# A change to a kernel

A Trainium2 kernel in raw Bass. Each change is traced through the code before it is run; then its result is given, and at the end why.

## The inputs

From the reference program:

~~~python
kernel_name = 'mk_flamingo_gated_d2_seqx_r8_715ac1'
~~~

The reference program's inputs, by name, type and shape:

~~~text
x: float32 [8, 128, 256]
ctx_2048: float32 [8, 128, 256]
g_xattn: float32 [2]
g_ffn: float32 [2]
L0_xattn_Wq: float32 [256, 256]
L0_xattn_bq: float32 [256]
L0_xattn_Wk: float32 [256, 256]
L0_xattn_bk: float32 [256]
L0_xattn_Wv: float32 [256, 256]
L0_xattn_bv: float32 [256]
L0_xattn_Wo: float32 [256, 256]
L0_xattn_bo: float32 [256]
L0_ffn_router_w: float32 [256, 8]
L0_ffn_gate_w: float32 [8, 256, 512]
L0_ffn_up_w: float32 [8, 256, 512]
L0_ffn_down_w: float32 [8, 512, 256]
L1_xattn_q_w: float32 [256, 256]
L1_xattn_q_b: float32 [256]
L1_xattn_k_w: float32 [256, 256]
L1_xattn_k_b: float32 [256]
L1_xattn_v_w: float32 [256, 256]
L1_xattn_v_b: float32 [256]
L1_xattn_k_img_w: float32 [256, 256]
L1_xattn_k_img_b: float32 [256]
L1_xattn_v_img_w: float32 [256, 256]
L1_xattn_v_img_b: float32 [256]
L1_xattn_o_w: float32 [256, 256]
L1_xattn_o_b: float32 [256]
L1_xattn_norm_q_w: float32 [256]
L1_xattn_norm_k_w: float32 [256]
L1_xattn_norm_k_img_w: float32 [256]
L1_ffn_ln1_w: float32 [256]
L1_ffn_ln2_w: float32 [256]
L1_ffn_wq: float32 [256, 2048]
L1_ffn_wk: float32 [256, 2048]
L1_ffn_wv: float32 [256, 2048]
L1_ffn_wo: float32 [2048, 256]
L1_ffn_gate_w: float32 [16, 256]
L1_ffn_eg_w: float32 [16, 176, 256]
L1_ffn_eu_w: float32 [16, 176, 256]
L1_ffn_ed_w: float32 [16, 256, 176]
L1_ffn_sg_w: float32 [352, 256]
L1_ffn_su_w: float32 [352, 256]
L1_ffn_sd_w: float32 [256, 352]
~~~

## The kernel

This version passes the check below. Parts that the changes do not touch are left out, as marked.

~~~python
from contextlib import ExitStack
import concourse.bass as bass
from concourse import mybir
F32 = mybir.dt.float32
F32R = mybir.dt.float32r
BF16 = mybir.dt.bfloat16
ALU = mybir.AluOpType
ACT = mybir.ActivationFunctionType
AX = mybir.AxisListType
B, S, D = 8, 128, 256
P = 128
T = B * S
C = D // P
XH, XD = 16, 16
AH, AD = 16, 128
E0, I0 = 8, 512
E1, I1, SI = 16, 176, 352
TOPK = 6
HALF = T // 2
# ... lines 20 to 22 left out
CTX = 4
SLOTS = T // P + E0 - 1
EW = 2 * C * I0 + I0 // P * D
SJ = -(-SI // P)
J1 = SJ + E1 * I1 // P
KEYS = [*range(B - CTX, B), *range(B - CTX)]
VEC = ["bv0", "bo0", "bk1", "bv1", "bo1", "nk1"]
COL = ["bk0", "bq0", "bq1", "nq1", "ln1", "ln2"]
class Chain:
    def __init__(self, eng, sem):
        self.eng, self.sem, self.base, self.n = eng, sem, 0, 0
    def link(self, ins):
        self.n += 1
        ins.then_inc(self.sem, 1)
        self.eng.wait_ge(self.sem, self.base + self.n)
# ... lines 38 to 40 left out
def after(eng, sem, n):
    if isinstance(n, int) and n <= 0:
        return
    eng.wait_ge(sem, n)
def build(nc, ctx_d, x_d, wx_d, vec_d, col_d, gate_d, rw0_d, rw1_d, moe0_d, moe1_d, attn_d, attnv_d, out_d):
    stack = ExitStack()
    with stack:
        def sb(name, shape, dt=F32, where=None):
            return (where or stack).enter_context(nc.sbuf_tensor(name, shape, dt))
        def sem(name):
            return stack.enter_context(nc.semaphore(name))
        PS = stack.enter_context(nc.psum_tensor("PS", [P, 8, 512], F32))
# ... lines 53 to 61 left out
        rank8 = sb("rank8", [P, E0])
        rw = sb("rw", [P, C, E0 + E1])
        tile_starts = sb("tile_starts", [P, B])
        upto = sb("upto", [P, E0, E0])
# ... lines 66 to 86 left out
        WE = sb("WE", [P, E0, EW], where=w0)
        FX = sb("FX", [P, B, D], where=w0)
        rT = sb("rT", [P, C, T], where=w0)
        class Xb:
            def __init__(m, n, where):
# ... lines 92 to 97 left out
                m.prob = [buf(f"prob{i}", XH, S) for i in range(2)]
                m.probT = buf("probT", XH, S)
                m.oT = buf("oT", 4, S)
                m.mx, m.rden, m.cx = buf("mx", XH), buf("rden", XH), buf("cx", XH, XD)
                if n == 0:
                    m.cT = [buf(f"cT{i}", C, S) for i in range(CTX)]
                    m.v17 = buf("v17", 3, XH, XD + 1)
                else:
                    m.sq = buf("sq", C, S)
        a = ExitStack()
# ... lines 108 to 121 stand in the diff
        route = sb("route", [P, B, E0], where=e)
        rexp = sb("rexp", [P, B, E0], where=e)
        hot = sb("hot", [P, B + 2, E0], where=e)
        sums_to = [sb(f"sums_to{n}", [P, 4 + B, E0], where=e) for n in (2, 4, 8)]
        rmax = sb("rmax", [P, B], where=e)
        rfirst = sb("rfirst", [P, B], where=e)
        place = sb("place", [P, B + 1, E0], where=e)
        more_than = sb("more_than", [P, E0, E0], where=e)
        tiles_of = sb("tiles_of", [P, E0], where=e)
        ends = sb("ends", [P, E0], where=e)
        starts = sb("starts", [P, E0], where=e)
        below = sb("below", [P, SLOTS, E0], where=e)
        posf = sb("posf", [P, B], where=e)
        pos = sb("pos", [P, B], mybir.dt.uint32, e)
        exf = sb("exf", [P, SLOTS], where=e)
# ... lines 137 to 142 stand in the diff
        tT = sb("tT", [P, C, T], where=l1)
        tTh = sb("tTh", [P, C, T], F32R, l1)
        tTl = sb("tTl", [P, C, T], F32R, l1)
        Z = sb("Z", [P, B, D], where=l1)
        araw = [sb(f"araw{i}", [P, 3 * D], where=l1) for i in range(2)]
        ah = [sb(f"ah{i}", [P, 3 * D], F32R, l1) for i in range(2)]
        al = [sb(f"al{i}", [P, 3 * D], F32R, l1) for i in range(2)]
        avraw = sb("avraw", [P, C, 2 * AD], where=l1)
        avh = sb("avh", [P, C, 2 * AD], F32R, l1)
        avl = sb("avl", [P, C, 2 * AD], F32R, l1)
# ... lines 153 to 201 left out
        class Xs:
            def __init__(s, n):
# ... lines 204 to 214 left out
                s.ctx_in = [sem(f"x{n}_ctx_in{i}") for i in range(CTX)]
        class f1:
# ... lines 217 to 233 left out
            w_in = [sem(f"f1_w_in{i}") for i in range(2)]
# ... lines 235 to 237 left out
            g_done = sem("f1_g_done")
            u_done = sem("f1_u_done")
# ... lines 240 to 247 left out
            tile_out = sem("f1_tile_out")
        xs = [Xs(0), Xs(1)]
        class Es:
            n_done, n_last, lg_done, ex_done, hot_done, place_done, pos_done = (
                sem("e_" + k) for k in ("n_done", "n_last", "lg_done", "ex_done", "hot_done", "place_done", "pos_done"))
            w_in, zero_in, scattered, ctx_in = (sem("e_" + k) for k in ("w_in", "zero_in", "scattered", "ctx_in"))
            gathered = [sem(f"e_gathered{b}") for b in range(B)]
            kv_done, kv_free, kms_done, krs_done = (sem("e_" + k) for k in ("kv_done", "kv_free", "kms_done", "krs_done"))
            k1_ready, kt_done, kt_free = (sem("e_" + k) for k in ("k1_ready", "kt_done", "kt_free"))
            xs_in = [sem("e_xs_in0"), sem("e_xs_in1")]
# ... lines 258 to 263 stand in the diff
        n_done, n_last, thi_done = (sem("n_" + k) for k in ("n_done", "n_last", "thi_done"))
        aw_in = [sem("aw_in0"), sem("aw_in1")]
        av_in, av_split = sem("av_in"), sem("av_split")
        aw_split, ring_done, ring_act, ring_dve, ahi_done = (
            sem(k) for k in ("aw_split", "ring_done", "ring_act", "ring_dve", "ahi_done"))
        masked, aexp_done, norm_done, wo_done = (sem(k) for k in ("masked", "aexp_done", "norm_done", "wo_done"))
        block = stack.enter_context(nc.Block())
        def pool_wait(pool, sm_, n):
            after(pool, sm_, n)
            if not isinstance(n, int):
                pool.sem_inc(pool_turns, 1)
        def barrier(eng, k):
            eng.drain().then_inc(phase_end, 1)
            eng.wait_ge(phase_end, 5 * k)
# ... lines 278 to 311 left out
        def head_product(pe, h, par, which, half, si, cs=range(C)):
# ... lines 313 to 326 left out
        def router_product(b):
            for c in range(C):
                m = nc.tensor.matmul(PS[:, 2, b * E0:(b + 1) * E0], rT[:, c, b * S:(b + 1) * S], rw[:, c, 0:E0], start=(c == 0), stop=(c == C - 1))
            return m
        def xattn_pe(pe, L):
            s, m_ = xs[L], xbs[L]
            half_of = {"K": (0, 0), "VQ"[1 - L]: (0, D), "VQ"[L]: (1, 0), "O": (1, D)}
            def weights(name, c, a0, a1):
                half, w0 = half_of[name]
                return WX[L][:, half, c, w0 + a0:w0 + a1]
# ... lines 337 to 352 left out
            def columns(name, b, src):
                out = bank(name, b)
                for o in range(C):
                    for c in range(C):
                        m = nc.tensor.matmul(out[:, o * P:(o + 1) * P], weights(name, c, o * P, (o + 1) * P), src[:, c, :], start=(c == 0), stop=(c == C - 1))
                m.then_inc(s.turn_done, 1)
            def rows(name, b, src):
                out = bank(name, b)
                for c in range(C):
                    m = nc.tensor.matmul(out[:, 0:D], src[:, c, :], weights(name, c, 0, D), start=(c == 0), stop=(c == C - 1))
                m.then_inc(s.turn_done, 1)
            def keys(b):
                pe.wait_ge(s.ctx_in[b % CTX], 16 * (b // CTX + 1))
                if b == 0:
                    pe.wait_ge(wx_in[0][0], 16)
                columns("K", b, m_.cT[b % CTX])
            def queries(b):
                read("xT", b)
                columns("Q", b, m_.xT)
# ... lines 372 to 421 left out
            def routed_turn(b):
                if b < MOST:
                    pe.wait_ge(Es.n_done, b + 1)
                else:
                    pe.wait_ge(Es.n_last, b - MOST + 1)
                rows_to_columns("F", b, FX[:, b, :])
            def input_turn(b):
                if b < MOST:
                    pe.wait_ge(n_done, b + 1)
                else:
                    pe.wait_ge(n_last, b - MOST + 1)
                rows_to_columns("F", b, FX[:, b, :])
            if L == 0:
# ... lines 435 to 437 left out
                for n in steps():
# ... lines 439 to 463 left out
                    if has(n + 2) and n not in (-2, 0):
                        rows("V", n + 2, m_.cT[(n + 2) % CTX])
# ... lines 466 to 532 left out
        def split_lo(lo, src, hi):
            return nc.vector.tensor_tensor(lo, src, hi.bitcast(F32), ALU.subtract)
        def xattn_act(act, L):
# ... lines 536 to 539 left out
            def copy(name, b, dst, n):
                nc.scalar.activation(dst, turn(name, b)[:, 0:n], ACT.Copy).then_inc(s.act_free, 1)
            def columns(name, b, dst):
                copy(name, b, dst[:, :, :].rearrange("p c s -> p (c s)"), D)
# ... lines 544 to 569 left out
            if L:
                for b in range(2):
                    act.wait_ge(Es.kt_free, KEYS.index(b) + 1)
                    for odd in range(2):
                        m = nc.scalar.activation(m_.k2T[b][:, :, odd, :], K1[:, b, :].rearrange("p (c s) -> p c s", c=C), ACT.Copy, scale=pair_rows[:, odd:odd + 1])
                    m.then_inc(s.keys_done, 1)
                key_columns(act, MOST, B)
# ... lines 577 to 579 left out
            def routed(b):
                nc.scalar.activation(rT[:, :, b * S:(b + 1) * S], turn("F", b)[:, 0:D].rearrange("p (c s) -> p c s", c=C), ACT.Copy).then_inc(s.act_free, 1)
            if L == 0:
                for n in steps():
# ... lines 584 to 587 left out
                    if has(n - 1):
                        columns("cxT", n - 1, m_.cxT)
# ... lines 590 to 609 left out
                    if n == -1:
                        columns("xT", 2, m_.xT)
# ... lines 612 to 614 left out
                    if has(n + 3) and n != -1:
                        columns("xT", n + 3, m_.xT)
                return
            for n in steps():
                if has(n + 2):
                    queries(n + 2)
                if has(n - 1):
                    columns("cxT", n - 1, m_.cxT)
# ... lines 623 to 625 left out
                if has(n + 3):
                    columns("xT", n + 3, m_.xT)
# ... lines 628 to 641 left out
        EARLY, MOST, FIRST = B // 2, B - 2, 2
        X_PARTS = [(0, FIRST), (FIRST, EARLY), (EARLY, B)]
        POWERS = [("ln1", 0, FIRST), ("ln1", FIRST, EARLY), *(("ln1", b, b + 1) for b in range(EARLY, B)), ("ln2", 0, EARLY), ("ln2", EARLY, MOST), ("ln2", MOST, MOST + 1), ("ln2", MOST + 1, B), ("ln3", 0, FIRST), ("ln3", FIRST, EARLY), ("ln3", EARLY, B),
                  ("ln4", 0, B)]
        INPUTS = [(0, 2), (2, 4), (4, MOST), (MOST, MOST + 1), (MOST + 1, B)]
# ... lines 647 to 665 left out
        def input_rows(eng, b):
            eng.wait_ge(in_power_done, 1 + [b0 <= b < b1 for b0, b1 in INPUTS].index(True))
            eng_ = nc.gpsimd if b < MOST else nc.vector
            eng_.tensor_scalar(FX[:, b, :], X[:, b, :], mv[:, b, 0:1], in_rstd[:, b:b + 1], ALU.subtract, ALU.mult).then_inc(n_done if b < MOST else n_last, 1)
        def input_high(act, b):
            act.wait_ge(xs[1].turn_done, turn_no[1]["F", b] + 1)
            for c in range(C):
                m = nc.scalar.activation(tTh[:, c, b * S:(b + 1) * S], turn_bank(1, "F", b)[:, c * P:(c + 1) * P], ACT.Copy, scale=col("ln1", c))
            m.then_inc(thi_done, 1)
        def input_low(dve, b):
            dve.wait_ge(thi_done, b + 1)
            for c in range(C):
                m = nc.vector.scalar_tensor_tensor(out=tTl[:, c, b * S:(b + 1) * S], in0=turn_bank(1, "F", b)[:, c * P:(c + 1) * P], scalar=col("ln1", c),
                                                   in1=tTh[:, c, b * S:(b + 1) * S].bitcast(F32), op0=ALU.mult, op1=ALU.subtract)
# ... lines 680 to 685 left out
        def ln_scale(out, src, b, eng=None):
            return (eng or nc.vector).tensor_scalar(out, src, mv[:, b, 0:1], rstd[:, b:b + 1], ALU.subtract, ALU.mult)
        def xattn_dve(dve, L, ch, rest_of_rows=None):
# ... lines 689 to 695 left out
            def softmax(b, g):
# ... lines 697 to 700 left out
                nc.vector.tensor_tensor(m_.prob[b % 2][:, 8 * g:8 * g + 8, :], sc, m8.unsqueeze(2).broadcast_to([P, 8, S]), ALU.subtract).then_inc(s.sub_done, 1)
# ... lines 702 to 707 left out
            def output(b):
# ... lines 709 to 716 left out
                elif L == 0 and b in (EARLY - 1, MOST - 1, MOST, B - 1):
# ... lines 718 to 721 left out
            if L == 0:
                for n in steps():
# ... lines 724 to 737 left out
                    if n == B - 1:
                        moments(ch, MOST, MOST + 1)
# ... lines 740 to 743 left out
                    if n == MOST - 1:
                        moments(ch, 0, EARLY)
                    if n == MOST:
                        moments(ch, EARLY, MOST)
                    if n == B - 1:
                        routed_row(MOST)
                moments(ch, MOST + 1, B)
                routed_row(B - 1)
                return
            for n in steps():
# ... lines 754 to 765 left out
                if n == B - 1:
                    input_rows(dve, MOST)
# ... lines 768 to 779 left out
        def routing_constants():
            for e in range(E0):
# ... lines 782 to 787 left out
            for e in range(E0):
                nc.gpsimd.memset(rank8[:, e:e + 1], float(E0 - e))
        def xattn_pool(pool, L):
# ... lines 791 to 822 left out
            for n in range(B):
# ... lines 824 to 836 left out
                if not L and n in (EARLY, MOST):
                    b0 = n // MOST * EARLY
# ... lines 839 to 849 left out
        def xattn_sp(sp):
            s = xs[0]
            def load(b):
                if b >= CTX:
                    sp.wait_ge(s.turn_done, turn_no[0]["V", b - CTX] + 1)
                sp.dma_start(xb0.cT[b % CTX][:, :, :], ctx_d[b]).then_inc(s.ctx_in[b % CTX], 16)
            def expert_weights(e):
                sp.dma_start(WE[:, e, :], moe0_d[e]).then_inc(Es.w_in, 16)
            def weights(i, half):
                sp.dma_start(WX[i][:, half, :, :], wx_d[i, half]).then_inc(wx_in[i][half], 16)
# ... lines 860 to 865 left out
            weights(0, 0)
            sp.dma_start(gates[:, :], gate_d.partition_broadcast(P)).then_inc(gate_in, 16)
            rows(1)
            weights(0, 1)
# ... lines 870 to 874 left out
            sp.dma_start(rw[:, :, 0:E0], rw0_d).then_inc(late_in, 16)
            sp.dma_start(rw[:, :, E0:E0 + E1], rw1_d).then_inc(late_in, 16)
            sp.dma_start(vecs[:, 2:, :].rearrange("p a d -> p (a d)"), vec_d[2 * D:].partition_broadcast(P)).then_inc(late_in, 16)
            for half in range(2):
                weights(1, half)
            for b in range(CTX, B):
                expert_weights(2 * (b - CTX))
                load(b)
                expert_weights(2 * (b - CTX) + 1)
# ... lines 884 to 887 left out
        def loop_tiles(eng, body, j0=0, last=0):
# ... lines 889 to 891 left out
            with eng.Fori(0, n - last) as i:
# ... lines 893 to 908 left out
        def moe_pe(pe):
            s = f1
            pe.wait_ge(late_in, 48)
            def logits():
                pe.wait_ge(s.t_done, 2 * C)
                for c in range(C):
                    for g in range(4):
                        m = nc.tensor.matmul(PS[32 * g:32 * g + E1, 3, 0:2 * S], rw[:, c, E0:], tT[:, c, 2 * S * g:2 * S * (g + 1)], start=(c == 0), stop=(c == C - 1))
# ... lines 917 to 935 left out
            def product(u, half, par, mat, opening=False):
                after(pe, (s.silu_done, s.a_done)[mat], u)
                t0 = half * HALF
                for c in range(C):
                    if opening:
                        pe.wait_ge(s.tlo, c + 1)
                    w0 = mat * D + c * P
                    m = three(pe, PS[:, mat, :], wh[par][:, w0:w0 + P], wl[par][:, w0:w0 + P],
                              tTh[:, c, t0:t0 + HALF], tTl[:, c, t0:t0 + HALF], c == 0, c == C - 1)
                m.then_inc((s.g_done, s.u_done)[mat], 1)
# ... lines 946 to 975 left out
            def tile(j, par, cnt):
                pe.wait_ge(s.w_split, 4 * j + 2)
                for half in range(2):
                    u = 2 * j + half
                    for mat in range(2):
                        if not (is_first(j) and half == 0):
                            product(u, half, par, mat)
                        if is_first(j) and half and mat == 0:
                            logits_back()
                    if half and is_last_tile(j):
                        sums_in_rows(0)
                        down_in_rows(u - 1, 0, par, 4 * j + 4)
                    elif half:
                        down(u - 1, 0, par, 4 * j + 4)
                    elif not is_first(j):
                        down(u - 1, 1, 1 - par, 4 * j)
                if isinstance(j, int) and j == SJ - 2:
                    pe.wait_ge(s.cw_done, 1)
                    for b in range(B):
                        m = nc.tensor.transpose(PS[0:E1, 2 + b // 4, b % 4 * S:(b % 4 + 1) * S], cw[:, b, :], ident[:, :])
                    m.then_inc(s.ct_done, 1)
# ... lines 997 to 999 left out
        def moe_act(act):
# ... lines 1001 to 1007 left out
            for half in range(2):
                for c in range(C):
                    act.wait_ge(s.t_done, C * half + c + 1)
                    nc.scalar.activation(tTh[:, c, half * HALF:(half + 1) * HALF], tT[:, c, half * HALF:(half + 1) * HALF], ACT.Copy).then_inc(s.thi, 1)
            def tile(j, par, cnt):
                for half in range(2):
                    if is_first(j) and half:
                        act.wait_ge(s.lg_out, 1)
                        nc.scalar.activation(pr[:, :, :], lg[:, :, :], ACT.Exp).then_inc(s.ex_done, 1)
                    u = 2 * j + half
                    act.wait_ge(s.g_done, u + 1)
                    after(act, s.a_done, u - 1)
                    nc.scalar.activation(act_s[half][:, :], PS[:, 0, :], ACT.Silu).then_inc(s.silu_done, 1)
                    if is_first(j) and half == 0:
                        act.wait_ge(s.lgt_done, 1)
                        nc.scalar.activation(lgT[:, :], PS[:, 3, 0:2 * S], ACT.Copy).then_inc(s.lgt_ready, 1)
                    if is_last_tile(j):
                        act.wait_ge(s.d_done, u - 1)
                        for c in range(C):
                            nc.scalar.activation(yT[:, c, half * HALF:(half + 1) * HALF], acc(half, c), ACT.Copy).then_inc(s.y_out, 1)
                    act.wait_ge(s.h_done, u + 1)
                    after(act, s.d_done, u - 1)
                    nc.scalar.activation(hhh[half][:, :], hh[half][:, :], ACT.Copy).then_inc(s.hi_done, 1)
                if isinstance(j, int) and j == SJ - 2:
                    act.wait_ge(s.ct_done, 1)
                    for half in range(2):
                        nc.scalar.activation(cwT[:, half * HALF:(half + 1) * HALF], PS[0:E1, 2 + half, :], ACT.Copy).then_inc(s.cwt_ready, 1)
            loop_tiles(act, tile, 0, 1)
        def moe_dve(dve, ch):
# ... lines 1037 to 1039 left out
            def unit(u, half, shared, loads=None):
                dve.wait_ge(s.u_done, u + 1)
# ... lines 1042 to 1053 left out
                split_lo(hhl[half][:, :], hh[half][:, :], hhh[half][:, :]).then_inc(s.lo_done, 1)
            def logits():
# ... lines 1056 to 1059 left out
                v.tensor_tensor(lg[:, :, :].rearrange("p (g k) e -> p g k e", k=2), scores, most.unsqueeze(3).broadcast_to([P, 4, 2, E1]), ALU.subtract).then_inc(s.lg_out, 1)
# ... lines 1061 to 1076 left out
            def weights():
                ch.link(v.tensor_reduce(red[:, :], wk[:, :, :], AX.X, ALU.add))
                ch.link(v.reciprocal(red[:, :], red[:, :]))
                v.tensor_tensor(cw[:, :, :], wk[:, :, :], wide(red[:, :]), ALU.mult).then_inc(s.cw_done, 1)
# ... lines 1081 to 1089 left out
            for half in range(2):
# ... lines 1091 to 1094 left out
                for c in range(C):
                    dve.wait_ge(s.thi, C * half + c + 1)
                    split_lo(tTl[:, c, cols_], tT[:, c, cols_], tTh[:, c, cols_]).then_inc(s.tlo, 1)
            for u, steps_ in enumerate(((logits,), (probabilities, largest), (chosen, weights), (), (), ())):
# ... lines 1099 to 1104 left out
        def moe_pool(pool):
            s = f1
            def split(j, par, a0, a1, k):
                nc.gpsimd.tensor_copy(wh[par][:, a0:a1], wraw[par][:, a0:a1]).then_inc(s.w_split, 1)
                pool_wait(pool, s.w_split, 4 * j + k + 1)
                nc.gpsimd.tensor_tensor(wl[par][:, a0:a1], wraw[par][:, a0:a1], wh[par][:, a0:a1].bitcast(F32), ALU.subtract).then_inc(s.w_split, 1)
            def tile(j, par, cnt):
                pool_wait(pool, s.w_in[par], 16 * cnt + 16)
                early = isinstance(j, int) and j < 2
                if not early:
                    pool_wait(pool, s.u_done, 2 * j - 2)
                split(j, par, 0, 2 * D, 0)
                if not early:
                    pool_wait(pool, s.d_done, 2 * j - 2)
                split(j, par, 2 * D, 3 * D, 2)
# ... lines 1120 to 1125 left out
        def moe_sp(sp):
            s = f1
            def weights(j):
                after(sp, s.w_split, 4 * j - 4)
                sp.dma_start(wraw[j % 2][:, :], moe1_d[j]).then_inc(s.w_in[j % 2], 16)
# ... lines 1131 to 1139 left out
            for j in range(SJ + 2):
                weights(j)
# ... lines 1142 to 1144 left out
            for r in range(J1 - SJ):
                token_weights(r)
                if r + SJ + 2 < J1:
                    weights(r + SJ + 2)
        def slots(eng, body):
            for j in range(3):
                body(j, j % 2, (j - 3) // 2 if j % 2 else (j - 4) // 2)
            pairs = (SLOTS - 5) // 2
            with eng.Fori(0, pairs) as i:
                body(2 * i + 3, 1, i)
                body(2 * i + 4, 0, i)
            for j in (SLOTS - 2, SLOTS - 1):
                body(j, j % 2, pairs)
        def is_last(j):
            return isinstance(j, int) and j == SLOTS - 1
        def is_first(j):
            return isinstance(j, int) and j == 0
        def is_second(j):
            return isinstance(j, int) and j == 1
        def tile_rows(d, j):
            return d.rearrange("(j p) n -> j p n", p=P)[bass.ds(j, 1), :, :].rearrange("a p n -> (a p) n")
        def ffn_pe(pe):
# ... lines 1167 to 1169 left out
            def keys_values(i):
                b = KEYS[i]
                after(pe, s.kv_free, 2 * i - 4 if i < MOST else 0)
                for c in range(C):
                    src = xb0.cT[b % CTX][:, c, :] if i < CTX else rT[:, c, b * S:(b + 1) * S]
                    m = nc.tensor.matmul(kv_bank(i), src, WX[1][:, 0, c, :], start=(c == 0), stop=(c == C - 1))
                m.then_inc(s.kv_done, 1)
# ... lines 1177 to 1179 left out
            keys_values(0)
            fill(2, 0)
            pe.wait_ge(s.hot_done, 1)
            pl = PS[:, 3, 0:(B + 1) * E0].rearrange("p (b e) -> p b e", e=E0)
# ... lines 1184 to 1186 left out
            keys_values(1)
            pe.wait_ge(s.place_read, 1)
            keys_values(2)
            pe.wait_ge(s.perm_done, 1)
            for c in range(C):
                for b in range(B):
                    m = nc.tensor.matmul(PS[:, 5, c * P:(c + 1) * P], FX[:, b, c * P:(c + 1) * P], perm[:, b, :], start=(b == 0), stop=(b == B - 1))
            m.then_inc(s.xt_done, 1)
            keys_values(3)
            def columns(par, loads):
                pe.wait_ge(s.xs_in[par], 16 * loads)
# ... lines 1198 to 1207 stand in the diff
                for k in range(I0 // P):
                    m = nc.tensor.transpose(PS[:, 4, k * P:(k + 1) * P], hs[:, k * P:(k + 1) * P], ident[:, :])
                m.then_inc(s.ht_done, 1)
            def down(j, par):
                e = pe.value_load(ex[0:1, bass.ds(j, 1)], min_val=0, max_val=E0 - 1)
                pe.wait_ge(s.ht_ready, j + 1)
                w = WE[:, bass.ds(e, 1), 2 * C * I0:EW].rearrange("p a (k n) -> p (a k) n", n=D)
                for k in range(I0 // P):
# ... lines 1216 to 1226 stand in the diff
                    keys_values(5)
                    down(0, 0)
                    pe.wait_ge(s.kv_free, 2 * MOST)
                    columns(1, 1)
                    return
                if not is_second(j):
# ... lines 1233 to 1239 stand in the diff
            pe.wait_ge(s.w_in, 16 * E0)
            slots(pe, tile)
            turn_hidden(SLOTS - 1)
            down(SLOTS - 1, (SLOTS - 1) % 2)
            for i in range(MOST, B):
                keys_values(i)
            for i in range(B):
                if i == MOST:
                    pe.wait_ge(s.kt_free, 3)
                    fill(15, 2)
                pe.wait_ge(s.k1_ready, 1 if i < MOST else 2)
                after(pe, s.kt_free, i - 3)
# ... lines 1252 to 1257 stand in the diff
                nc.scalar.activation(K1[:, KEYS[i], :], PS[:, i % 4, 0:D], ACT.Copy).then_inc(Es.kt_free, 1)
        def ffn_act(act):
            s = Es
            act.wait_ge(s.lg_done, 1)
            nc.scalar.activation(rexp[:, :, :].rearrange("p b e -> p (b e)"), PS[:, 2, 0:B * E0], ACT.Exp, scale=-1.0).then_inc(s.ex_done, 1)
            def columns(j, par):
                act.wait_ge(s.xt_done, j + 1)
                nc.scalar.activation(xsT[par][:, :, :].rearrange("p c s -> p (c s)"), PS[:, 5, 0:D], ACT.Copy).then_inc(s.xt_ready, 1)
            def hidden_columns(j):
# ... lines 1267 to 1280 stand in the diff
            key_columns(act, 0, MOST)
        def kv_bank(i):
            return PS[:, (1, 7, 3)[i % 3] if i < MOST else 4 + i - MOST, :]
        def normalise_keys(dve, i0, i1, group):
            dve.wait_ge(Es.krs_done, group)
            for i in range(i0, i1):
                b = KEYS[i]
                m = nc.vector.scalar_tensor_tensor(out=K1[:, b, :], in0=K1[:, b, :], scalar=krs8[:, i:i + 1], in1=vec("nk1"), op0=ALU.mult, op1=ALU.mult)
            m.then_inc(Es.k1_ready, 1)
# ... lines 1290 to 1295 left out
        def ffn_dve(dve, ch):
# ... lines 1297 to 1310 left out
            ch.link(v.tensor_tensor(rexp[:, :, :], route[:, :, :], rmax[:, :].unsqueeze(2).broadcast_to([P, B, E0]), ALU.is_equal))
            ch.link(v.tensor_tensor(rexp[:, :, :], rexp[:, :, :], rank8[:, :].unsqueeze(1).broadcast_to([P, B, E0]), ALU.mult))
            ch.link(v.tensor_reduce(rfirst[:, :], rexp[:, :, :], AX.X, ALU.max))
            tokens_hot = hot[:, 1:B + 1, :]
            v.tensor_tensor(tokens_hot, rexp[:, :, :], rfirst[:, :].unsqueeze(2).broadcast_to([P, B, E0]), ALU.is_equal).then_inc(s.hot_done, 1)
# ... lines 1316 to 1321 left out
            v.tensor_copy(place[:, :, :].rearrange("p b e -> p (b e)"), PS[:, 3, 0:(B + 1) * E0]).then_inc(s.place_read, 1)
            dve.wait_ge(s.place_read, 1)
            ch.link(v.tensor_tensor(more_than[:, :, :], place[:, B, :].unsqueeze(2).broadcast_to([P, E0, B]),
                                    tile_starts[:, :].unsqueeze(1).broadcast_to([P, E0, B]), ALU.is_gt))
            ch.link(v.tensor_reduce(tiles_of[:, :], more_than[:, :, :], AX.X, ALU.add))
            ch.link(v.tensor_tensor(more_than[:, :, :], upto[:, :, :], tiles_of[:, :].unsqueeze(1).broadcast_to([P, E0, E0]), ALU.mult))
            ch.link(v.tensor_reduce(starts[:, :], more_than[:, :, :], AX.X, ALU.add))
            ch.link(v.tensor_tensor(place[:, 0:B, :], place[:, 0:B, :], starts[:, :].unsqueeze(1).broadcast_to([P, B, E0]), ALU.add))
# ... lines 1330 to 1335 left out
            ch.link(v.tensor_tensor(below[:, :, :], ends[:, :].unsqueeze(1).broadcast_to([P, SLOTS, E0]),
                                    tile_ids[:, :].unsqueeze(2).broadcast_to([P, SLOTS, E0]), ALU.is_le))
            ch.link(v.tensor_reduce(exf[:, :], below[:, :, :], AX.X, ALU.add))
            ch.link(v.tensor_scalar(exf[:, :], exf[:, :], float(E0 - 1), None, ALU.min))
            v.tensor_copy(ex[:, :], exf[:, :]).then_inc(s.experts_done, 1)
            def keys_values(i0, i1, done=True):
                for i in range(i0, i1):
                    b = KEYS[i]
                    dve.wait_ge(s.kv_done, i + 1)
                    v.tensor_tensor(K1[:, b, :], kv_bank(i)[:, 0:D], vec("bk1"), ALU.add).then_inc(s.kv_free, 1)
                    v.tensor_tensor(V1[:, b, :, 0:XD], kv_bank(i)[:, D:2 * D].rearrange("p (h d) -> p h d", d=XD),
                                    vec("bv1").rearrange("p (h d) -> p h d", d=XD), ALU.add).then_inc(s.kv_free, 1)
                    dve.wait_ge(s.kv_free, 2 * i + 1)
                    m = mean_square(K1[:, b, :], kjunk[:, :], kms8[:, i:i + 1])
                    if i < i1 - 1 or not done:
                        ch.link(m)
                if done:
                    m.then_inc(s.kms_done, 1)
            def output_rows(j, par, stores):
# ... lines 1355 to 1371 stand in the diff
            keys_values(MOST, B)
        def ffn_pool(pool):
            s = Es
            pool.wait_ge(s.n_done, MOST)
            pool.wait_ge(s.n_last, B - MOST)
            pool.wait_ge(s.zero_in, 16)
# ... lines 1378 to 1387 stand in the diff
                nc.gpsimd.indirect_dma_start(FX[:, b, :], None, ys_d, bass.IndirectOffsetOnAxis(pos[:, b:b + 1], 0)).then_inc(s.gathered[b], 16)
                if b == FIRST:
                    keys_power(MOST, B, 2)
                if b == FIRST + 1:
                    power(pool, "ln3")
                if b == FIRST + 3:
                    power(pool, "ln3", FIRST)
        def ffn_sp(sp):
            s = Es
            def load(j, par):
                sp.dma_start(xs_s[par][:, :], tile_rows(xs_d, j)).then_inc(s.xs_in[par], 16)
            def store(j, par):
                sp.wait_ge(s.y_ready, j + 1)
                sp.dma_start(tile_rows(ys_d, j), y_s[par][:, :]).then_inc(s.y_out[par], 16)
            def tile(j, par, i):
                if not is_first(j) and not (isinstance(j, int) and j + 2 >= SLOTS):
                    sp.wait_ge(s.xt_done, j + 1)
                    load(j + 2, par)
                if not is_first(j):
                    store(j - 1, 1 - par)
            sp.wait_ge(s.lg_done, 1)
            rest = B - CTX
# ... lines 1410 to 1415 stand in the diff
            store(SLOTS - 1, (SLOTS - 1) % 2)
        PRE_RING, PER_RING, PRE_RA, PRE_RD, PER_R = 8, 12, 6, 2, 6
        LOOPS = (AH - 4) // 4
        def attn_pe(pe):
            def proj(h, par, which, half, si):
                head_product(pe, h, par, which, half, si)
            def values(k, si):
                value_product(pe, k, si)
            def pairs(lhs, rhs, half, si):
                for t in range(4):
                    a0 = half * HALF + t * S
                    m = nc.tensor.matmul(PS[:, si % 4, t * S:(t + 1) * S], lhs[:, a0:a0 + S], rhs[:, a0:a0 + S], start=True, stop=True)
# ... lines 1428 to 1517 left out
        def attn_act(act):
            def copy(dst, half, r, si, done):
                act.wait_ge(ring_done, r + 1)
                nc.scalar.activation(dst[:, half * HALF:(half + 1) * HALF], PS[:, si % 4, :], ACT.Copy).then_inc(done, 1)
# ... lines 1522 to 1527 left out
            def values(k, place, r, si):
                act.wait_ge(ring_done, r + 1)
                nc.scalar.activation(v4[:, place:place + 2, 2 * k * S:(2 * k + 2) * S].rearrange("p s (t d) -> p s t d", d=AD),
                                     PS[:, si % 4, :].rearrange("p (t s d) -> p s t d", s=2, d=AD), ACT.Copy).then_inc(ring_act, 1)
# ... lines 1532 to 1548 left out
            input_high(act, MOST)
# ... lines 1550 to 1562 left out
        def attn_dve(dve, ch):
# ... lines 1564 to 1567 left out
            def low_part(h, half, si):
                dve.wait_ge(ahi_done, 2 * h + half + 1)
                cols = slice(half * HALF, (half + 1) * HALF)
                split_lo(oTl[:, cols], PS[:, si % 4, :], oTh[:, cols]).then_inc(ring_dve, 1)
# ... lines 1572 to 1612 left out
        def attn_pool(pool):
            def split(h, par, dst, src, n, k):
                nc.gpsimd.tensor_copy(ah[par][:, dst:dst + n], araw[par][:, src:src + n]).then_inc(aw_split, 1)
                pool_wait(pool, aw_split, 4 * h + k + 1)
                nc.gpsimd.tensor_tensor(al[par][:, dst:dst + n], araw[par][:, src:src + n], ah[par][:, dst:dst + n].bitcast(F32), ALU.subtract).then_inc(aw_split, 1)
            def value_weights(m):
                pool_wait(pool, av_in, 16 * m + 16)
                if isinstance(m, int) and m == 1:
                    pool_wait(pool, ring_done, PRE_RING)
                elif not (isinstance(m, int) and m == 0):
                    pool_wait(pool, ring_done, PRE_RING + (2 * m - 3) * PER_RING + 10)
                nc.gpsimd.tensor_copy(avh[:, :, :], avraw[:, :, :]).then_inc(av_split, 1)
                pool_wait(pool, av_split, 2 * m + 1)
                nc.gpsimd.tensor_tensor(avl[:, :, :], avraw[:, :, :], avh[:, :, :].bitcast(F32), ALU.subtract).then_inc(av_split, 1)
            def head(h, par, cnt, first=False, pair=None):
                pool_wait(pool, aw_in[par], 16 * cnt + 16)
                if not first:
                    pool_wait(pool, ring_done, PRE_RING + (h - 2) * PER_RING - 4)
# ... lines 1631 to 1633 left out
                if not first:
                    pool_wait(pool, wo_done, h - 1)
# ... lines 1636 to 1657 left out
        def attn_sp(sp):
            def load(par, src):
                sp.dma_start(araw[par][:, :], src).then_inc(aw_in[par], 16)
            def load_values(m):
                after(sp, av_split, 2 * m)
                sp.dma_start(avraw[:, :, :].rearrange("p c n -> p (c n)"), attnv_d[bass.ds(m, 1), :, :].rearrange("a p n -> (a p) n")).then_inc(av_in, 16)
            def load_heads(i):
                for par in range(2):
                    sp.wait_ge(aw_split, 4 * (2 * i + par) - 4)
                    load(par, attn_d[bass.ds(2 * i + par, 1), :, :].rearrange("a p n -> (a p) n"))
# ... lines 1668 to 1688 left out
        def _(pool):
# ... lines 1690 to 1704 left out
            power(pool, "ln2", MOST)
            power(pool, "ln2", MOST + 1)
# ... lines 1707 to 1732 left out
        def _(dve):
# ... lines 1734 to 1767 left out
            for b in range(B - 1):
                add_experts(dve, ch, b)
                if b == FIRST - 1:
                    moments(ch, 0, FIRST)
                    normalise_keys(dve, MOST, B, 2)
# ... lines 1773 to 1787 left out
def kernel(**inputs):
# ... lines 1789 to 1792 left out
    def columns(m):
        return m.reshape(C, P, -1).transpose(1, 0, 2)
    def cross(k, v, q, o):
        return np.stack([columns(np.concatenate([m.T for m in two], axis=1)) for two in ((k, v), (q, o))])
    def expert_tiles(gate, up, down, J):
        pad = ((0, J * P - gate.shape[0]), (0, 0))
        g, u, d = (np.pad(m, pad) for m in (gate, up, down))
        cols = [m.reshape(J, P, C, P).transpose(0, 3, 2, 1).reshape(J, P, D) for m in (g, u)]
        return np.concatenate(cols + [d.reshape(J, P, D)], axis=2)
    def by_partition(w):
        return w.reshape(E0, -1, P, w.shape[2]).transpose(0, 2, 1, 3).reshape(E0, P, -1)
    heads = [a["L1_ffn_" + k].reshape(C, P, AH, AD).transpose(2, 1, 0, 3).reshape(AH, P, D) for k in ("wq", "wk")]
    arrays = {
# ... lines 1806 to 1814 left out
        "rw0": columns(a["L0_ffn_router_w"]),
        "rw1": columns(a["L1_ffn_gate_w"].T),
# ... lines 1817 to 1830 left out
~~~

## The check

Each version is built for the chip and then run in the instruction-level simulator with its race detector on. The run must end, and the outputs must be finite and agree with the reference within bounds. A version can fail by a data race, a semaphore race, a deadlock, NaN or inf, wrong values, a read of memory that it has not written, or a refusal by the build. The simulator fills memory that was never written with NaN and refuses most reads of bytes that still belong to an earlier tile.

## Change 1, to the kernel above

~~~diff
--- before.py
+++ after.py
@@ -108,14 +108,10 @@
         xb0 = Xb(0, a)
         a.close()
         e = ExitStack()
-        xs_s = [sb(f"xs_s{i}", [P, D], where=e) for i in range(2)]
-        xsT = [sb(f"xsT{i}", [P, C, P], where=e) for i in range(2)]
+        xsT = [sb(f"xsT{i}", [P, C, P], F32R, e) for i in range(2)]
         gs2 = sb("gs", [P, 2, I0], where=e)
         gs = [gs2[:, i, :] for i in range(2)]
         perm = gs2[:, :, :].rearrange("p a n -> p (a n)").rearrange("p (b s) -> p b s", b=B)
-        hs = sb("hs", [P, I0], where=e)
-        hT = sb("hT", [P, I0 // P, P], where=e)
-        y_s = [sb(f"y_s{i}", [P, D], where=e) for i in range(2)]
         kms8 = sb("kms8", [P, B], where=e)
         krs8 = sb("krs8", [P, B], where=e)
         kjunk = sb("kjunk", [P, D], where=e)
@@ -137,6 +133,13 @@
         ex = sb("ex", [P, SLOTS], mybir.dt.int32, e)
         K1 = sb("K1", [P, B, D], where=e)
         V1 = sb("V1", [P, B, XH, XD + 1], where=e)
+        xsTl = [sb(f"xsTl{i}", [P, C, P], F32R, e) for i in range(2)]
+        wgh = [sb(f"wgh{i}", [P, C, I0], F32R, e) for i in range(2)]
+        xs_s = [sb(f"xs_s{i}", [P, D], where=e) for i in range(2)]
+        hs = sb("hs", [P, I0], where=e)
+        hT = sb("hT", [P, I0 // P, P], where=e)
+        y_s = [sb(f"y_s{i}", [P, D], where=e) for i in range(2)]
+        wgl = [sb(f"wgl{i}", [P, C, I0], F32R, e) for i in range(2)]
         e.close()
         w0.close()
         l1 = ExitStack()
@@ -258,6 +261,8 @@
             y_out = [sem("e_y_out0"), sem("e_y_out1")]
             xt_done, xt_ready, g_done, u_done, silu_done = (sem("e_" + k) for k in ("xt_done", "xt_ready", "g_done", "u_done", "silu_done"))
             place_read, ids_done, perm_done, h_ready, ht_done, ht_ready, d_done, y_ready = (sem("e_" + k) for k in ("place_read", "ids_done", "perm_done", "h_ready", "ht_done", "ht_ready", "d_done", "y_ready"))
+            xt_low, w_high = sem("e_xt_low"), sem("e_w_high")
+            w_low = [sem(f"e_w_low{i}") for i in range(2)]
             sums_done, experts_done, zeroed = sem("e_sums_done"), sem("e_experts_done"), sem("e_zeroed")
         z_done = sem("z_done")
         in_stats, in_power_done = sem("in_stats"), sem("in_power_done")
@@ -1198,10 +1203,17 @@
                 for c in range(C):
                     m = nc.tensor.transpose(PS[:, 5, c * P:(c + 1) * P], xs_s[par][:, c * P:(c + 1) * P], ident[:, :])
                 m.then_inc(s.xt_done, 1)
-            def up(e, par, mat, done):
-                w = WE[:, bass.ds(e, 1), mat * C * I0:(mat + 1) * C * I0].rearrange("p a (c n) -> p (a c) n", c=C)
+            def up(j, par, mat, done):
+                out = PS[:, 2 * mat + par, :]
                 for c in range(C):
-                    m = nc.tensor.matmul(PS[:, 2 * mat + par, :], xsT[par][:, c, :], w[:, c, :], start=(c == 0), stop=(c == C - 1))
+                    pe.wait_ge(s.w_high, 4 * j + 2 * mat + c + 1)
+                    nc.tensor.matmul(out, xsT[par][:, c, :], wgh[mat][:, c, :], start=(c == 0), stop=False)
+                    if mat == 0 and c == 0:
+                        pe.wait_ge(s.xt_low, j + 1)
+                    nc.tensor.matmul(out, xsTl[par][:, c, :], wgh[mat][:, c, :], start=False, stop=False)
+                for c in range(C):
+                    pe.wait_ge(s.w_low[(mat + c) % 2], 2 * j + mat + 1)
+                    m = nc.tensor.matmul(out, xsT[par][:, c, :], wgl[mat][:, c, :], start=False, stop=(c == C - 1))
                 m.then_inc(done, 1)
             def turn_hidden(j):
                 pe.wait_ge(s.h_ready, j + 1)
@@ -1216,11 +1228,10 @@
                     m = nc.tensor.matmul(PS[:, 6 + par, 0:D], hT[:, k, :], w[:, k, :], start=(k == 0), stop=(k == I0 // P - 1))
                 m.then_inc(s.d_done, 1)
             def tile(j, par, i):
-                e = pe.value_load(ex[0:1, bass.ds(j, 1)], min_val=0, max_val=E0 - 1)
                 pe.wait_ge(s.xt_ready, j + 1)
-                up(e, par, 0, s.g_done)
+                up(j, par, 0, s.g_done)
                 if is_first(j):
-                    up(e, par, 1, s.u_done)
+                    up(j, par, 1, s.u_done)
                     pe.wait_ge(s.ctx_in, 16 * C)
                     keys_values(4)
                     turn_hidden(0)
@@ -1233,7 +1244,7 @@
                     turn_hidden(j - 1)
                 if not is_last(j):
                     columns(1 - par, i + 3 - par)
-                up(e, par, 1, s.u_done)
+                up(j, par, 1, s.u_done)
                 if not is_second(j):
                     down(j - 1, 1 - par)
             pe.wait_ge(s.experts_done, 1)
@@ -1252,6 +1263,11 @@
                 for c in range(C):
                     m = nc.tensor.transpose(PS[:, i % 4, c * P:(c + 1) * P], K1[:, KEYS[i], c * P:(c + 1) * P], ident[:, :])
                 m.then_inc(s.kt_done, 1)
+        def expert_columns(e, mat, c):
+            a0 = (mat * C + c) * I0
+            return WE[:, bass.ds(e, 1), a0:a0 + I0].rearrange("p a n -> p (a n)")
+        def low_weights(eng, e, mat, c, done):
+            eng.tensor_tensor(wgl[mat][:, c, :], expert_columns(e, mat, c), wgh[mat][:, c, :].bitcast(F32), ALU.subtract).then_inc(done, 1)
         def key_columns(act, i0, i1):
             for i in range(i0, i1):
                 act.wait_ge(Es.kt_done, i + 1)
@@ -1267,14 +1283,33 @@
                 act.wait_ge(s.ht_done, j + 1)
                 nc.scalar.activation(hT[:, :, :].rearrange("p k s -> p (k s)"), PS[:, 4, :], ACT.Copy).then_inc(s.ht_ready, 1)
             def tile(j, par, i):
+                e = None if is_last(j) else expert(j + 1)
                 act.wait_ge(s.g_done, j + 1)
                 nc.scalar.activation(gs[par][:, :], PS[:, par, :], ACT.Silu).then_inc(s.silu_done, 1)
                 if is_first(j):
+                    weights(e, 0)
+                    act.wait_ge(s.u_done, 1)
+                    weights(e, 1)
                     hidden_columns(0)
-                elif not is_second(j):
+                    columns(1, 1)
+                    return
+                if not is_second(j):
                     hidden_columns(j - 1)
                 if not is_last(j):
                     columns(j + 1, 1 - par)
+                    weights(e, 0)
+                    act.wait_ge(s.u_done, j + 1)
+                    weights(e, 1)
+            def expert(j):
+                return act.value_load(ex[0:1, bass.ds(j, 1)], min_val=0, max_val=E0 - 1)
+            def weights(e, mat):
+                for c in range(C):
+                    nc.scalar.activation(wgh[mat][:, c, :], expert_columns(e, mat, c), ACT.Copy).then_inc(s.w_high, 1)
+            act.wait_ge(s.experts_done, 1)
+            act.wait_ge(s.w_in, 16 * E0)
+            e = expert(0)
+            weights(e, 0)
+            weights(e, 1)
             columns(0, 0)
             slots(act, tile)
             hidden_columns(SLOTS - 1)
@@ -1355,17 +1390,46 @@
                 dve.wait_ge(s.d_done, j + 1)
                 after(dve, s.y_out[par], 16 * stores)
                 v.tensor_copy(y_s[par][:, :], PS[:, 6 + par, 0:D]).then_inc(s.y_ready, 1)
+            def low_columns(j, par):
+                dve.wait_ge(s.xt_ready, j + 1)
+                split_lo(xsTl[par][:, :, :].rearrange("p c s -> p (c s)"), PS[:, 5, 0:D], xsT[par][:, :, :].rearrange("p c s -> p (c s)")).then_inc(s.xt_low, 1)
+            def expert(j):
+                return dve.value_load(ex[0:1, bass.ds(j, 1)], min_val=0, max_val=E0 - 1)
+            def low_gates(j, e):
+                for c in range(C if is_first(j) else 1):
+                    dve.wait_ge(s.w_high, 4 * j + c + 1)
+                    low_weights(v, e, 0, c, s.w_low[c])
+            def low_ups(j, e):
+                for c in range(0 if is_first(j) else 1, C):
+                    dve.wait_ge(s.w_high, 4 * j + c + 3)
+                    low_weights(v, e, 1, c, s.w_low[1 - c])
             def tile(j, par, i):
+                e = None if is_last(j) else expert(j + 1)
+                if not is_first(j) and not is_last(j):
+                    low_columns(j + 1, 1 - par)
                 dve.wait_ge(s.u_done, j + 1)
                 dve.wait_ge(s.silu_done, j + 1)
                 v.tensor_tensor(hs[:, :], gs[par][:, :], PS[:, 2 + par, :], ALU.mult).then_inc(s.h_ready, 1)
+                if not is_last(j):
+                    low_gates(j + 1, e)
                 if is_first(j):
                     keys_values(4, MOST)
                     output_rows(0, 0, 0)
+                    low_columns(1, 1)
+                    low_ups(1, e)
                     normalise_keys(dve, 0, MOST, 1)
-                elif not is_second(j):
+                    return
+                if not is_second(j):
                     output_rows(j - 1, 1 - par, i + 1)
-            keys_values(0, 4, False)
+                if not is_last(j):
+                    low_ups(j + 1, e)
+            dve.wait_ge(s.experts_done, 1)
+            e = expert(0)
+            low_gates(0, e)
+            keys_values(0, 1, False)
+            low_columns(0, 0)
+            low_ups(0, e)
+            keys_values(1, 4, False)
             slots(dve, tile)
             output_rows(SLOTS - 1, (SLOTS - 1) % 2, (SLOTS - 1) // 2)
             dve.wait_ge(s.kms_done, 1)
@@ -1378,10 +1442,22 @@
             pool.wait_ge(s.pos_done, 1)
             for b in range(B):
                 nc.gpsimd.indirect_dma_start(xs_d, bass.IndirectOffsetOnAxis(pos[:, b:b + 1], 0), FX[:, b, :], None).then_inc(s.scattered, 16)
+            def low_parts(j):
+                e = pool.value_load(ex[0:1, bass.ds(j, 1)], min_val=0, max_val=E0 - 1)
+                pool_wait(pool, s.w_high, 4 * j + 2)
+                low_weights(nc.gpsimd, e, 0, 1, s.w_low[1])
+                pool_wait(pool, s.w_high, 4 * j + 3)
+                low_weights(nc.gpsimd, e, 1, 0, s.w_low[1])
+            def tile(j, par, i):
+                if not is_last(j):
+                    low_parts(j + 1)
+                if is_first(j):
+                    keys_power(0, MOST, 1)
             def keys_power(b0, b1, group):
                 pool.wait_ge(s.kms_done, group)
                 nc.gpsimd.tensor_tensor(krs8[:, b0:b1], kms8[:, b0:b1], mhalf[:, b0:b1], ALU.pow).then_inc(s.krs_done, 1)
-            keys_power(0, MOST, 1)
+            pool.wait_ge(s.experts_done, 1)
+            slots(pool, tile)
             for par in range(2):
                 pool.wait_ge(s.y_out[par], 16 * ((SLOTS + 1 - par) // 2))
             for b in range(B):
@@ -1410,6 +1486,7 @@
             for c in range(C):
                 sp.dma_start(rT[:, c, 0:rest * S].rearrange("p (b s) -> p b s", b=rest), ctx_d[0:rest, :, c, :].rearrange("b p s -> p b s")).then_inc(s.ctx_in, 16)
             sp.wait_ge(s.scattered, 16 * B)
+            sp.wait_ge(s.kv_done, CTX)
             load(1, 1)
             load(2, 0)
             slots(sp, tile)
~~~

### Trace

1. Hunks in order.
 - Region `e`: `xsT` becomes F32R. `xs_s`, `hs`, `hT`, `y_s` move behind `V1`. New are `xsTl`, `wgh` and `wgl`: 2 KiB, 8 KiB and 8 KiB per partition.
 - Semaphores `xt_low`, `w_high`, `w_low[0..1]` are new.
 - PE `up` makes three F32R products per column block into bank `2*mat+par`.
 - PE `tile` drops its `value_load`.
 - `expert_columns` and `low_weights` are new helpers.
 - ACT writes `wgh`. DVE writes `xsTl` and part of `wgl`.
 - Pool writes the rest of `wgl` in a `slots` loop, and `keys_power(0, MOST, 1)` moves into its tile 0.
 - SP gains `sp.wait_ge(s.kv_done, CTX)`.

2. Placement. Do the new buffers cover `xb0.cT`, which PE reads until `keys_values(3)`? `xs_s` is guarded by the new SP wait. `hs`, `hT` and `y_s` are first written after `u_done` 1, and PE issues tile 0 after `keys_values(3)`. `wgh` and `wgl`, though, are written before `keys_values(0)` is drained. In `e`, the bytes before `xsTl` come to about 27.5 KiB, so `wgh` ends near 37.6 KiB and `wgl` starts near 45.6 KiB. `cT` starts at about 27.1 KiB plus the buffers of lines 92 to 97, which are left out. The order looks built to put `cT` between the two, but the printed lines do not settle it. The total space cannot be formed either.

3. Operands. `wgl` is F32R in SBUF, written by VectorE and Pool from `WE` and `wgh.bitcast(F32)`, the same form that `moe_pool` uses for `wl`. Pool touches no PSUM. `split_lo` has one PSUM input, `PS[:, 5, 0:D]`, and one SBUF input. Each matmul output is 512 fp32, one bank. Both matmul operands are F32R in all three products. These are legal. The start flag is on the first matmul only, and stop on the last low one.

4. `w_high`. ACT before the slots: `weights(e, 0)` gives 1, 2 and `weights(e, 1)` gives 3, 4. Tile j then gives 4(j+1)+1 to 4(j+1)+4. PE waits for `4*j + 2*mat + c + 1`; at j=0 these are 1, 2, 3, 4 and at j=7 they are 29 to 32. ACT is the only incrementer, so each threshold names one write. DVE and Pool read `WE` without waiting on `w_in`, but ACT waits `16 * E0` before the first `w_high`, so the order is inherited.

5. Overwrite of `wgh[0]`. In tile j ACT writes it after `g_done` j+1. PE's reads are then finished. The DVE and Pool reads for tile j are finished too, because PE waited for both `w_low` semaphores before the matmul that raises `g_done`. `wgh[1]` follows `u_done` in the same way.

6. `xsTl` and bank 5. DVE writes `xsTl[1-par]` in tile j. Its previous reader is PE tile j-1, and DVE had waited `u_done` j in its tile j-1. The bank-5 read comes after `xt_ready`, so ACT has left the bank. PE next writes bank 5 in `columns` of tile j+1, after `up` waited `xt_low` j+2. For tile 0, `up` waits `xt_low` 1 before `columns(1, 1)`. No conflict in the bank.

7. Deadlock at the start. DVE: `low_gates(0)` needs `w_high` 2, which comes from ACT alone. `keys_values(0, 1)` gives `kv_free` 2, which PE's `keys_values(3)` needs. `low_columns(0, 0)` needs `xt_ready` 1, whose product PE issues before `keys_values(3)`. Then `low_ups(0)` and `keys_values(1, 4)`. In tile 0 PE's `keys_values(4)` needs `kv_free` 4, already given. DVE's `low_columns(1, 1)` needs PE `columns(1, 1)`, which needs `kv_free` 12 from `keys_values(4, MOST)`, issued earlier on DVE. Pool's `keys_power` waits `kms_done` 1, given by that same call, and `normalise_keys` comes after it. Nothing circles.

8. Middle and last trips. Tile 7: DVE does `low_columns(8)`, the product, `low_gates(8)`, `output_rows(6)`, `low_ups(8)`. ACT's `columns(8)` needs `ht_done` 7, which needs `h_ready` 7 from DVE's tile 6. Tile 14 skips every part for j+1. Pool's loop covers j+1 = 1 to 14. The counts close.

9. `w_low` thresholds. PE waits `w_low[(mat + c) % 2]` for `2*j + mat + 1`: semaphore 0 for (0,0) then (1,1), semaphore 1 for (0,1) then (1,0). For j≥1 DVE alone raises semaphore 0 and Pool alone raises semaphore 1, each in that order. For j=0 the ranges `C if is_first(j)` and `0 if is_first(j)` make DVE raise semaphore 1 as well: `low_gates(0)` gives 1, `low_ups(0)` gives 2. So semaphore 1 has two incrementers. Is DVE's second increment ordered before Pool's first?

10. Pool's first increment is in `low_parts(1)`, after `experts_done` and `w_high >= 6`. The sixth `w_high` is ACT's `weights(e, 0)` in tile 0, after `g_done` 1. `g_done` 1 follows PE's waits for `w_high` 1 and 2, `xt_low` 1, `w_low[0]` 1 and `w_low[1]` 1. All these precede DVE's `low_ups(0, e)`, which DVE issues after `low_columns(0, 0)`. No wait in the chain covers DVE's write of `wgl[1][:, 0, :]`. ACT needs `u_done` only for `weights(e, 1)`, which is `w_high` 7.

11. Consequence. At j=0, mat=1, c=0 PE waits `w_low[1] >= 2`. Two different increments can meet it: DVE's for (1,0) of tile 0, or Pool's for (0,1) of tile 1. In the second case PE reads `wgl[1][:, 0, :]` with nothing ordering DVE's write before it. The engines are independent and only semaphores order them. In simulated time DVE is likely far ahead, because Pool waits through a matmul group, a Silu and two copies. The values would then be right, but the order is not enforced.

12. Does a later line close it? Pool's turn increments touch `pool_turns` only, and its `kms_done` wait comes after `low_parts(1)`. The wait for 3 at j=1 needs all three increments, so only the wait for 2 is exposed. Semaphore 0 has DVE alone and is sound.

13. Weighing. Deadlock, operand and PSUM questions close. The placement in step 2 stays open for want of lines. The one printed fault is the unordered pair of increments on `e_w_low1` before PE's wait for 2, reached in tile 0. The forecast is that the race detector reports a semaphore race there, with some chance that it judges by the observed order and lets the run pass.

Verdict before the run: it fails with a semaphore race (chance of passing: 27 in 100).

### Result

The version failed with a semaphore race.

~~~text
SemaphoreRace: Pool (I-504) increments semaphore 233:e_w_low1 from 2 to 3 and is not ordered after PE (I-3149)'s wait for it >= 2, which can be met by DVE (I-6181) (incremented it to 2) and also by this update: on hardware the wait may pass after either.
~~~

## Trying a fix

Steps 9 to 11 found it: `e_w_low1` is semaphore 1, DVE's update to 2 is `low_ups(0, e)`, and Pool's update from 2 to 3 is `low_parts(1)`. The repair must order Pool's first increment after DVE's two; one wait before Pool's loop does that.

~~~diff
--- before.py
+++ after.py
@@ -1458,4 +1458,5 @@
                 nc.gpsimd.tensor_tensor(krs8[:, b0:b1], kms8[:, b0:b1], mhalf[:, b0:b1], ALU.pow).then_inc(s.krs_done, 1)
             pool.wait_ge(s.experts_done, 1)
+            pool.wait_ge(s.w_low[1], 2)
             slots(pool, tile)
             for par in range(2):
~~~

Before the loop only DVE raises `w_low[1]`, to 2, so every Pool increment now follows those that PE's waits for 1 and 2 count. DVE's second increment needs `xt_ready` 1 and no Pool loop work, so no cycle appears. Later tiles leave this semaphore to Pool alone. The remaining risk is the placement of `wgh` and `wgl` beside `cT`, which rests on left-out lines, and some other fault that this report hid. Chance of passing: 82 in 100.

The patched version passed the check.

The run confirms that the reported race is gone and that no other fault shows in the check; it was not run on a chip. The patch cures the fault. "must order Pool's first increment after DVE's two" is too strict: order after PE's wait for 2 would also do. Pool gives up only a start of its loop before DVE's second increment; the same wait could stand in `low_parts` before its first `low_weights`.

## Why change 1 failed

For a wait for at least a count, an increment that it did not count, and that could also meet it in place of a counted one, must be ordered after the wait or after the increments that it counted. That rule is settled from the tools' source. The Trainium skill's architecture overview says that engines run in parallel and synchronize only through semaphores, so a chip could let PE read `wgl[1][:, 0, :]` too early. Before the change PE read `WE` directly, behind `w_in`.

The trace in hindsight. The forecast was right, and by the true cause: steps 9 to 11 found the two incrementers, the missing order and the exposed wait.

One step is false. Step 2 says "about 27.5 KiB": the printed shapes before `xsTl` sum to 27,480 bytes, 26.8 KiB. Hence `wgh` ends near 36.8 KiB, not "37.6 KiB", and `wgl` starts near 44.8 KiB, not "45.6 KiB".

Step 2's placement rested on left-out lines and a guess at intent. The patched version keeps the same placement and adds one wait on Pool, so its pass settles the space, overlap and deadlock doubts for the build and simulator only.

To carry over. When more than one engine raises a counting semaphore, list who makes each increment; a first trip that is assigned differently is easy to miss. For each wait, check that every increment that it does not count is ordered after that wait, or after every increment that the wait counts, not merely after an earlier one.
